# A change to a kernel

A Trainium2 kernel in Tile for eight cores. Each change is traced through the code before it is run; then its result is given, and at the end why.

## The inputs

From the reference program:

~~~python
kernel_name = 'mk_macaron_d1_jaxref_r8_800db0'
~~~

The reference program's inputs, by name, type and shape, before any split over the cores:

~~~text
L0_attn_x: bfloat16 [1, 2048, 128]
L0_attn_Wq: bfloat16 [128, 128]
L0_attn_Wk: bfloat16 [128, 128]
L0_attn_Wv: bfloat16 [128, 128]
L0_attn_Wo: bfloat16 [128, 128]
L0_attn_gn_weight: bfloat16 [128]
L0_attn_gn_bias: bfloat16 [128]
L0_ffn_Wqkv: bfloat16 [6, 128, 3072]
L0_ffn_q_scale: bfloat16 [6, 64]
L0_ffn_k_scale: bfloat16 [6, 64]
L0_ffn_Wo: bfloat16 [6, 1024, 128]
L0_ffn_ln_g: bfloat16 [6, 128]
L0_ffn_ln_b: bfloat16 [6, 128]
L0_ffn_W1: bfloat16 [6, 128, 682]
L0_ffn_b1: bfloat16 [6, 682]
L0_ffn_W2: bfloat16 [6, 341, 128]
L0_ffn_b2: bfloat16 [6, 128]
~~~

## The kernel

This version passes the check below. Parts that the changes do not touch are left out, as marked.

~~~python
import math
from contextlib import ExitStack
import ml_dtypes
import numpy as np
import concourse.bass as bass
import concourse.tile as tile
from concourse import mybir
F32 = mybir.dt.float32
BF = mybir.dt.bfloat16
ALU = mybir.AluOpType
ACT = mybir.ActivationFunctionType
AX = mybir.AxisListType
DEP = 6
OWN = 256
TK = 288
TX = 289
LNEXP = "natural_log_exp_and_others"
NEG = -1.0e30
def input_shard_spec():
    return {}
def _consts():
    bf = ml_dtypes.bfloat16
# ... lines 23 to 30 left out
    tabs = np.tile(tabs, (1, 4, 1)).transpose(1, 0, 2)
# ... lines 32 to 60 left out
    c["mb"] = np.tile(mb, (4, 1)).astype(bf)
    ohq = np.tile(np.eye(32), (4, 8))
# ... lines 63 to 67 left out
    m0 = np.stack([np.tile(mb, (4, 1))] * 8)
# ... lines 69 to 77 left out
    D = np.zeros((128, 8, 128))
# ... lines 79 to 93 left out
    c["rw"] = rw.astype(np.float32)
    return c
class K:
    def __init__(self, tc, ins, outs, es, pid, safe):
        self.tc, self.ins, self.outs, self.pid, self.safe = tc, ins, outs, pid, safe
        self.nc = tc.nc
        ep = es.enter_context
        self.cp = ep(tc.tile_pool(name="cp" + "s" * safe, bufs=1))
        self.wp = ep(tc.tile_pool(name="wp" + "s" * safe, bufs=1))
        self.wk = ep(tc.tile_pool(name="wk" + "s" * safe, bufs=1))
        self.w1 = ep(tc.tile_pool(name="w1" + "s" * safe, bufs=1))
        self.st = ep(tc.tile_pool(name="st" + "s" * safe, bufs=1))
        self.w2 = ep(tc.tile_pool(name="w2" + "s" * safe, bufs=2))
        self.pm = ep(tc.tile_pool(name="pm" + "s" * safe, bufs=2, space=bass.MemoryType.PSUM))
        self.psim = ep(tc.tile_pool(name="psim" + "s" * safe, bufs=1, space=bass.MemoryType.PSUM))
        self.pre = None
        self.gelus = []
    def px(self, s, shape, dt=F32):
        return self.pm.tile(shape, dt, name=f"px{s}", tag=f"px{s}")
    def sb(self, i, shape, dt=F32):
        return self.psim.tile(shape, dt, name=f"S{i}", tag=f"S{i}")
    def load_consts(self):
        nc, cp = self.nc, self.cp
        pid = self.pid
        C = _consts()
        self.c = {}
        ins = self.ins
        x = ins["L0_attn_x"]
        xr = x[0]
        self.xin = cp.tile([128, 3, 128], BF, name="xin")
        ho = ((pid + 7) % 8) * 256 + 223
        nc.sync.dma_start(out=self.xin[0:33, 0, :], in_=xr[bass.ds(ho, 33), :])
        for i in range(2):
            nc.sync.dma_start(out=self.xin[:, 1 + i, :], in_=xr[bass.ds(pid * 256 + 128 * i, 128), :])
        def pack(keys, q, core=False):
            arrs = [C[k] for k in keys]
# ... lines 130 to 135 left out
            t = cp.tile([128, flat.shape[-1]], dt, name="k_" + keys[0])
# ... lines 137 to 147 left out
        q = nc.scalar
        pack(["ident", "mean", "cmb"], nc.sync)
        if self.safe:
            pack(["identf"], nc.sync)
        pack(["flag", "rw"], q, True)
        rows = self.wk.tile([14, 128], BF, name="rows", tag="P0")
        q.dma_start(out=rows[0:6, :], in_=ins["L0_ffn_ln_g"][:, :])
        q.dma_start(out=rows[6:12, :], in_=ins["L0_ffn_ln_b"][:, :])
        q.dma_start(out=rows[12:13, :], in_=ins["L0_attn_gn_weight"][:].rearrange("(o f) -> o f", o=1))
        q.dma_start(out=rows[13:14, :], in_=ins["L0_attn_gn_bias"][:].rearrange("(o f) -> o f", o=1))
        qs = self.wk.tile([6, 2, 64], BF, name="qs", tag="U1")
        for k, name in enumerate(("q", "k")):
            q.dma_start(out=qs[:, k, :], in_=ins[f"L0_ffn_{name}_scale"][:, :])
        self.qs = qs
        pack(["tabs"], q)
        self.first = self.load_w(0)
        q = nc.sync
        pack(["oh", "eb", "mb", "ohq", "d2", "e2"], q)
        pack(["m0", "onesrow"], q, True)
        self.rest = [
            lambda: pack(["dec", "qdec", "kdec"], nc.sync),
            lambda: pack(([] if self.safe else ["identf"]) + ["hm", "hmp", "b16", "cm"], nc.sync),
        ]
        b2r = cp.tile([65, 2, 128], BF, name="b2r")
        b1r = cp.tile([65, 2, 2, 342], BF, name="b1r")
        nc.gpsimd.memset(b1r[:], 0.0)
        for i in range(2):
            q.dma_start(
                out=b1r[0:65:32, i, :, 0:341], in_=ins["L0_ffn_b1"][3 * i : 3 * i + 3, :].rearrange("o (t c) -> o t c", t=2)
            )
            q.dma_start(out=b2r[0:65:32, i, :], in_=ins["L0_ffn_b2"][3 * i : 3 * i + 3, :])
        self.rows, self.b1r, self.b2r = rows, b1r, b2r
        self.eps = cp.tile([128, 1], F32, name="eps")
        nc.vector.memset(self.eps[:], 1e-5)
        self.seen = cp.tile([128, 256], F32, name="seen")
        nc.gpsimd.memset(self.seen[:], 0.0)
        self.ones1 = cp.tile([128, 1], F32, name="ones1")
        nc.vector.memset(self.ones1[:], 1.0)
        self.lnb = cp.tile([128, 1], F32, name="lnb")
        nc.vector.memset(self.lnb[:], 10.0 * math.log(2.0))
    def small_params(self):
        nc, cp = self.nc, self.cp
        ps = self.px(1, [128, 64], BF)
        idn = self.c["ident"]
        rep = self.wk.tile([6, 2, 2, 4, 32], BF, name="rep", tag="U0")
        for k in range(2):
            nc.vector.tensor_copy(
                rep[:, k], self.qs[:, k, :].rearrange("l (t d) -> l t d", t=2).unsqueeze(2).to_broadcast([6, 2, 4, 32])
            )
        self.after(nc.tensor.transpose(ps[:, 0:14], self.rows[:], idn[0:14, 0:14]), self.varmm)
        for i in range(4):
            t = nc.tensor.transpose(
                ps[:, 20 + 6 * i : 26 + 6 * i], rep[:, i // 2, i % 2].rearrange("l r d -> l (r d)"), idn[0:6, 0:6]
            )
            self.after(t, self.varmm)
        self.col = cp.tile([128, 44], F32, name="col")
        nc.vector.tensor_copy(self.col[:, 0:14], ps[:, 0:14])
        nc.vector.tensor_copy(self.col[:, 20:44], ps[:, 20:44])
        self.lnbb = cp.tile([128, 6], BF, name="lnbb")
        nc.vector.tensor_copy(self.lnbb[:], ps[:, 6:12])
        self.gnb = cp.tile([128, 1], BF, name="gnb")
        nc.vector.tensor_copy(self.gnb[:], ps[:, 13:14])
    def load_w(self, l):
        nc, ins = self.nc, self.ins
        W = {}
        W["raw"] = raw = self.st.tile([128, 2048], BF, name="wqkr", tag="wqkr")
        if l == 0:
            nc.sync.dma_start(out=raw[:], in_=ins["L0_ffn_Wqkv"][l, :, 0:2048])
        W["v"] = self.st.tile([128, 1024], BF, name="wv", tag="wv")
        nc.sync.dma_start(out=W["v"][:], in_=ins["L0_ffn_Wqkv"][l, :, 2048:3072])
        W["o"] = self.st.tile([128, 8, 128], BF, name="wo", tag="wo")
        nc.sync.dma_start(out=W["o"][:], in_=ins["L0_ffn_Wo"][l].rearrange("(c p) f -> p c f", p=128))
        W["qk"] = self.wp.tile([128, 2048], BF, name=f"wqk{l}")
        if l:
            nc.sync.dma_start(out=raw[:], in_=ins["L0_ffn_Wqkv"][l, :, 0:2048])
        W["w1"] = self.wp.tile([128, 2, 342], BF, name=f"w1{l}")
        nc.gpsimd.memset(W["w1"][:, :, 341:342], 0.0)
        nc.sync.dma_start(out=W["w1"][:, :, 0:341], in_=ins["L0_ffn_W1"][l].rearrange("p (t c) -> p t c", t=2))
        W["w2"] = self.wp.tile([114, 3, 128], BF, name=f"w2{l}")
        nc.gpsimd.memset(W["w2"][:, 2, :], 0.0)
        nc.sync.dma_start(out=W["w2"][:, 0:2, :], in_=ins["L0_ffn_W2"][l, 0:228, :].rearrange("(c p) f -> p c f", p=114))
        nc.sync.dma_start(out=W["w2"][0:113, 2, :], in_=ins["L0_ffn_W2"][l, 228:341, :])
        return W
    def order_qk(self, l, W):
        nc = self.nc
        src = W["raw"][:].rearrange("p (k a h t d) -> p k t a h d", k=2, a=4, h=4, t=2)
        dst = W["qk"][:].rearrange("p (k a t h d) -> p k t a h d", k=2, a=4, t=2, h=4)
        for k in (1, 0):
            for t in range(2):
                i = (nc.gpsimd if l else nc.vector).tensor_copy(dst[:, k, t], src[:, k, t])
                if l or not k:
                    self.after(i, self.came if l else self.xs0)
    def tables(self, l, W):
        nc = self.nc
        tabs = self.c["tabs"]
        t8 = self.wp.tile([128, 2, 2, 2, TK], BF, name=f"t8{l}")
        for k in (1, 0):
            ca, sb_ = 20 + 12 * k + l, 26 + 12 * k + l
            for i, (tab, col, neg) in enumerate(((0, ca, 1.0), (1, sb_, -1.0), (0, sb_, 1.0), (1, ca, 1.0))):
                j = nc.gpsimd.tensor_scalar(
                    t8[:, k, i % 2, i // 2, :], tabs[:, 2 * k + tab, :], self.col[:, col : col + 1], neg, ALU.mult, ALU.mult
                )
                if l:
                    self.after(j, self.came)
        W["t8"] = t8
    def prep_v(self, l, W, pt, late):
        nc = self.nc
        for p in range(8):
            t = nc.tensor.transpose(pt[:, 128 * p : 128 * p + 128], W["v"][:, 128 * p : 128 * p + 128], self.c["ident"][:])
            if l == 0:
                self.after(t, self.varmm)
        W["vt"] = wvt = self.w1.tile([128, 1024], BF, name="wvt", tag="wvt")
        i = nc.scalar.activation(wvt[:], pt[:], ACT.Copy)
        if late is not None:
            self.after(i, late)
        W["M"] = self.wp.tile([128, 16, 128], BF, name=f"M{l}")
    def prep_b1(self, l, W, banks, late, behind=None):
        nc = self.nc
        b0 = 32 * (l % 3)
        one = self.c["onesrow"][b0 : b0 + 1, 1, 0:1]
        for u in range(2):
            o, br = banks[u][b0 : b0 + 1, :], self.b1r[b0 : b0 + 1, l // 3, u, :]
            mm = nc.tensor.matmul(
                o, lhsT=self.lnbb[:, l : l + 1], rhs=W["w1"][:, u, :], start=True, stop=False, tile_position=(0, b0),
                skip_group_check=True,
            )
            if behind is not None:
                self.after(mm, behind)
            nc.tensor.matmul(o, lhsT=one, rhs=br, start=False, stop=True, tile_position=(b0, b0), skip_group_check=True)
            self.after(nc.scalar.activation(br, o, ACT.Copy), late)
        nc.gpsimd.tensor_scalar(W["w1"][:], W["w1"][:], self.col[:, l : l + 1], None, ALU.mult)
    def prep_m(self, W, n, bank, behind, late, dve=False):
        nc = self.nc
        half, e = n // 2, n % 2
        for i in range(4):
            p = 4 * half + i
            mm = nc.tensor.matmul(
                bank[:, 128 * i : 128 * i + 128],
                lhsT=W["vt"][64 * e : 64 * e + 64, 128 * p : 128 * p + 128],
                rhs=W["o"][64 * e : 64 * e + 64, p, :],
                start=True, stop=True, tile_position=(64 * e, 0),
            )
            if behind is not None:
                self.after(mm, behind)
        dst = W["M"][:].rearrange("p (a b) f -> p b a f", b=2)[:, e, 4 * half : 4 * half + 4, :]
        src = bank[:].rearrange("p (a f) -> p a f", f=128)
        i = nc.vector.tensor_copy(dst, src) if dve else nc.scalar.activation(dst, src, ACT.Copy)
        if late is not None:
            self.after(i, late)
    def lnexp(self):
        if self.pre is not None and not self.gelus:
            return
        i = self.nc.scalar.preload_act_table_set(LNEXP)
        for g in self.gelus:
            self.after(i, g)
        self.pre, self.gelus = i, []
    def after(self, i, j):
        self.tc.add_manual_dep(
            i.ins, j.ins.name, mybir.DependencyInfo(mybir.DependencyClass.NoSync, mybir.DependencyReason.DATA), reason="order"
        )
    def sync(self, i, j):
        self.tc.add_manual_dep(
            i.ins, j.ins.name, mybir.DependencyInfo(mybir.DependencyClass.Sync, mybir.DependencyReason.DATA), reason="group"
        )
    def tact(self, *a, **k):
        i = self.nc.scalar.activation(*a, **k)
        if self.pre is not None:
            self.after(i, self.pre)
        return i
    def busy(self, bank, n, behind, w=512):
        for i in range(n):
            mm = self.nc.tensor.matmul(
                bank if w < 512 else bank[:], lhsT=self.c["ident"][:],
                rhs=self.c["tabs"][:, 0:2, 0:256] if w == 512 else self.c["ident"][:, 0:w], start=True, stop=True, skip_group_check=True,
            )
            if behind is not None:
                self.after(mm, behind)
        return mm
    def ln_rstd(self, s, xc, n, rstd):
        nc = self.nc
        sq = self.wk.tile([128, TX], BF, name="lnsq", tag=f"lnsq{s}")
        nc.scalar.activation(sq[:, 0:n], xc[:, 0:n], ACT.Square)
        var = self.px(s, [128, n])
        self.varmm = nc.tensor.matmul(var[:], lhsT=self.c["mean"][:], rhs=sq[:, 0:n], start=True, stop=True)
        self.tact(var[:], var[:], ACT.Ln, bias=self.eps[:])
        return self.tact(rstd[:, 0:n], var[:], ACT.Exp, scale=-0.5)
    NK = (160, 128)
    K0 = (0, 160)
    XH = (34, 2)
    def attn(self, W, own=None, nxt=None):
        nc, c = self.nc, self.c
        X = self.X
        wq = W["qk"][:].rearrange("p (k g t m) -> p k g t m", k=2, g=4, t=2)
        t8 = W["t8"]
        xs = self.xs
        if xs is None:
            xs = self.w2.tile([128, TK], BF, name="xs", tag="xs")
        KR = self.wk.tile([128, 2, 4, TK], BF, name="KR", tag="KR")
        d = [dict(), dict()]
        banks = {(0, 1): ("S0", "S1", "S2"), (1, 1): ("S3", "px1"), (1, 0): ("S0", "S1"), (0, 0): ("S2", "S3")}
        def shift(s):
            if self.xs is not None:
                return
            n, k0 = self.NK[s], self.K0[s]
            nc.vector.tensor_copy(xs[0:64, k0 : k0 + n], X[s][0:64, 2 : 2 + n])
            i = nc.vector.tensor_copy(xs[64:128, k0 : k0 + n], X[s][64:128, 1 : 1 + n])
            if s == 0:
                self.xs0 = i
        def keysT(s):
            px = self.px(s, [128, 2, 128], BF)
            for i in range(4):
                nc.tensor.transpose(
                    px[64 * (i % 2) : 64 * (i % 2) + 64, i // 2, :], xs[:, 128 * s + 32 * i : 128 * s + 32 * i + 64], c["ident"][:],
                    tile_position=(0, 64 * (i % 2)),
                )
            Xw = self.wk.tile([128, 2, 128], BF, name="Xw", tag=f"Xw{s}")
            d[s]["Xw"] = Xw
            return nc.vector.tensor_copy(Xw[:], px[:])
        def span(s, k):
            return (self.K0[s], self.NK[s]) if k else (32 + 128 * s, 128)
        def proj(s, k):
            p0, n = span(s, k)
            qb = self.wk.tile([128, 8, n], BF, name="qb", tag=f"qb{s}{k}")
            sq = self.wk.tile([128, 8, n], BF, name="sq", tag=f"sq{s}{k}")
            if k:
                d[s]["ss"] = self.px(s, [128, self.NK[s]])
            per = 512 // n
            for b, tag in enumerate(banks[s, k]):
                cs = list(range(per * b, min(8, per * b + per)))
                ps = (self.pm if tag[0] == "p" else self.psim).tile([128, len(cs), n], F32, name=tag, tag=tag)
                for j, cc in enumerate(cs):
                    d[s]["pjmm"] = nc.tensor.matmul(ps[:, j, :], lhsT=wq[:, k, cc % 4, cc // 4], rhs=xs[:, p0 : p0 + n], start=True, stop=True)
                if (s, k, b) in ((0, 1, 1), (0, 0, 1)):
                    nc.vector.tensor_copy(qb[:, cs[0] : cs[-1] + 1, :], ps[:])
                else:
                    d[s]["qbi", k] = nc.scalar.activation(qb[:, cs[0] : cs[-1] + 1, :], ps[:], ACT.Copy)
            d[s]["qb", k], d[s]["sq", k] = qb, sq
        def squares(s, k):
            p0, n = span(s, k)
            qb, sq, ss = d[s]["qb", k], d[s]["sq", k], d[s]["ss"]
            for t in range(2):
                sl = slice(4 * t, 4 * t + 4)
                if k:
                    nc.scalar.activation(sq[:, sl, :], qb[:, sl, :], ACT.Square)
                else:
                    (nc.vector if s or t else nc.gpsimd).tensor_tensor(sq[:, sl, :], qb[:, sl, :], qb[:, sl, :], ALU.mult)
                for g in range(4):
                    o = self.NK[s] - n
                    mm = nc.tensor.matmul(
                        ss[32 * g : 32 * g + 32, o : o + n], lhsT=c["oh"][:, k, :], rhs=sq[:, 4 * t + g, :],
                        start=(k == 1 and t == 0), stop=(k == 0 and t == 1), tile_position=(0, 32 * g), skip_group_check=True,
                    )
                    if s == 0 and k == 0:
                        d[0].setdefault("ssmm", []).append(mm)
                    d[s]["sslast"] = mm
        def rot(s, k):
            p0, n = span(s, k)
            qb = d[s]["qb", k][:].rearrange("p (t g) n -> p t g n", t=2)
            if k:
                ma = KR[:, :, :, p0 : p0 + n]
            else:
                QR = self.wk.tile([128, 2, 4, 128], BF, name="QR", tag=f"QR{s}")
                d[s]["QR"] = QR
                ma = QR[:]
            mb = self.w1.tile([128, 2, 4, n], BF, name="mb", tag=f"mb{s}{k}")
            shp = [128, 2, 4, n]
            i = nc.vector.tensor_tensor(ma, qb, t8[:, k, 0, :, p0 : p0 + n].unsqueeze(2).to_broadcast(shp), ALU.mult)
            if s:
                self.after(i, self.xs0)
            d[s]["mb", k] = nc.vector.tensor_tensor(mb[:], qb[:, ::-1], t8[:, k, 1, :, p0 : p0 + n].unsqueeze(2).to_broadcast(shp), ALU.mult)
            e0 = nc.vector if s == 0 and k == 0 else nc.gpsimd
            e1 = nc.gpsimd if s == 0 and k == 1 else nc.vector
            d[s]["ma", k] = ma
            def add():
                for t, eng in ((0, e0), (1, e1)):
                    i = eng.tensor_tensor(ma[:, t], ma[:, t], mb[:, t], ALU.add)
                return i
            if s or k:
                add()
            return add
        def rnorm(s, ks):
            n = self.NK[s]
            sc = self.w2.tile([128, n], F32, name="ssc", tag=f"ssc{s}")
# ... lines 431 to 434 left out
            rT = self.w2.tile([128, n], BF, name="rT", tag=f"rT{s}")
# ... lines 436 to 440 left out
        def norm(s, k):
# ... lines 442 to 444 left out
            bcs = self.wk.tile([128, 4, n], BF, name="bcs", tag=f"bcs{s}{k}")
            pb = []
            for i in range(2):
                t = d[s].pop("pb0", None) if (s, k, i) == (1, 0, 0) else None
                if t is None:
                    t = self.sb(i, [128, 2, n]) if (s, k) == (1, 0) else self.px(s, [128, 2, n])
                pb.append(t)
            for j in range(2):
                for b in range(2):
                    r = slice(64 * b, 64 * b + 64)
                    d[s]["pb", k] = nc.tensor.matmul(
                        pb[b][:, j, :], lhsT=c["eb"][r, k, j, :], rhs=rT[r, o : o + n], start=True, stop=True,
                        tile_position=(64 * b, 0),
                    )
            if (s, k) == (1, 0):
                for i in d[0]["ssmm"]:
                    self.after(i, d[1]["pb", 0])
            for b in range(2):
                i = nc.scalar.activation(bcs[:, 2 * b : 2 * b + 2, :], pb[b][:], ACT.Copy)
                if (s, k) == (0, 1):
                    self.after(i, self.rTB)
                    last = i
                if k == 0:
                    d[s]["bcs0"] = i
                if (s, k) == (1, 0):
                    self.after(d[0]["bcs1"], i)
# ... lines 471 to 477 left out
        def bank(s, i, shape):
            return self.sb(i % 4, shape) if s else self.px(i % 4 // 2, shape)
        def sim(s):
            S = [bank(s, h, [128, 256]) for h in range(4)]
            for wi in range(2):
                for h in range(4):
                    r = slice(32 * h, 32 * h + 32)
                    i = nc.tensor.matmul(
                        S[h][:, 128 * wi : 128 * wi + 128], lhsT=c["m0" if s == 0 and wi == 0 else "mb"][r, :], rhs=c["ohq"][r, 0:128],
                        start=(wi == 0), stop=False, tile_position=(32 * h, 0), skip_group_check=True,
                    )
            d[s]["S"] = S
        def sim2(s, wi, behind=None):
            QR, S = d[s]["QR"], d[s]["S"]
            for wi in (wi,):
                for g in range(4):
                    for t in range(2):
                        for par in range(2):
                            i = 2 * wi + par
                            for h in range(4):
# ... lines 498 to 505 left out
                                if behind is not None:
                                    self.after(mm, behind)
            return mm
        def soft(s):
            S = d[s]["S"]
            P = self.wk.tile([128, 4, 256], BF, name="P", tag=f"P{s}")
# ... lines 512 to 515 left out
            for h in range(4):
                i = nc.tensor.matmul(
                    den[32 * h : 32 * h + 32, :], lhsT=c["d2"][:], rhs=P[:, h, :], start=True, stop=True, tile_position=(0, 32 * h)
                )
                self.sync(i, e)
            d[s]["den"] = i
            ld = self.wk.tile([128, 256], F32, name="ld", tag=f"ld{s}")
            self.tact(ld[:], den[:], ACT.Ln)
            rd = self.wk.tile([128, 256], BF, name="rd", tag=f"rd{s}")
            d[s]["rdi"] = self.tact(rd[:], ld[:], ACT.Exp, scale=-1.0)
            nc.gpsimd.tensor_tensor(ld[:], ld[:], ld[:], ALU.mult)
            nc.gpsimd.tensor_tensor(self.seen[:], self.seen[:], ld[:], ALU.add)
            d[s].update(P=P, rd=rd)
        def spread(s, behind=None):
# ... lines 530 to 539 left out
            d[s].update(pd=pd, spread=mm)
            return mm
        def pnorm(s):
            P, pd = d[s]["P"], d[s]["pd"]
            for h2 in range(2):
                nc.vector.tensor_tensor(P[:, 2 * h2 : 2 * h2 + 2, :], P[:, 2 * h2 : 2 * h2 + 2, :], pd[h2][:], ALU.mult)
        def pv(s):
            P, Xw = d[s]["P"], d[s]["Xw"]
            U = self.wk.tile([128, 4, 4, 4, 32], BF, name="U", tag=f"U{s}")
# ... lines 549 to 568 left out
        def mout(s):
            U = d[s]["U"]
            po = bank(s, 7, [128, 4, 128])
            if s and nxt is None:
                self.busy(po, 2, d[0]["spread"])
            po = po[:, 0, :].rearrange("p (a b) -> p a b", a=4)
            for w in (slice(0, 4),) if s else (slice(0, 2), slice(2, 4)):
                for g in range(4):
                    for h in range(4):
                        mm = nc.tensor.matmul(
                            po[:, w], lhsT=W["M"][:, 4 * g + h, :], rhs=U[:, w, h, g, :],
                            start=(h == 0 and g == 0 and w.start == 0), stop=(h == 3 and g == 3), skip_group_check=True,
                        )
                        if s:
                            self.after(mm, d[0]["spread"] if 4 * g + h < 6 else d[0]["pv"])
            d[s]["mout"] = self.moutmm = mm
            po = po.rearrange("p a b -> p (a b)")
            if s:
                own = X[s][:, self.XH[s] : self.XH[s] + 128]
                nc.vector.tensor_tensor(own, po, own, ALU.add)
            else:
                self.po0 = po
        shift(0)
        if own is not None:
            self.order_qk(0, W)
        proj(0, 1)
        shift(1)
        proj(1, 1)
        squares(0, 1)
        rot(0, 1)
        proj(1, 0)
        rnorm(0, (1,))
        squares(1, 1)
        rot(1, 1)
        squares(1, 0)
        rnorm(1, (0, 1))
        norm(0, 1)
        proj(0, 0)
        if self.second:
            d[1]["pb0"] = self.sb(0, [128, 2, 128])
            self.busy(d[1]["pb0"][:, 0, 0:64], 14, d[0]["pjmm"], 64)
            self.busy(d[1]["pb0"][:, 0, 0:64], 24, d[1]["sslast"], 64)
        rot(1, 0)
        squares(0, 0)
        add = rot(0, 0)
        last = d[0]["qbi", 0]
        if own is not None:
            self.prep_m(W, 3, self.sb(3, [128, 512]), None, last)
        if nxt is not None and own is None:
            self.prep_v(*nxt, self.sb(0, [128, 1024], BF), last)
        norm(1, 1)
        rnorm(0, (0,))
        norm(1, 0)
        self.after(d[1]["n", 0, 0], d[0]["mx"])
        self.after(d[0]["n", 1, 128], d[1]["n", 0, 0])
        self.after(d[0]["mb", 0], d[0]["n", 1, 128])
        add()
        norm(0, 0)
        self.after(d[0]["n", 1, 0], d[0]["n", 0, 0])
        if own is not None:
            self.prep_v(*nxt, self.sb(2, [128, 1024], BF), d[1]["bcs0"])
            self.prep_b1(0, W, [self.sb(3, [128, 342]) for u in range(2)], d[1]["bcs0"], d[1]["pb", 0])
        if nxt is not None:
            self.prep_b1(*nxt, [self.px(1, [128, 342]) for u in range(2)], d[0]["bcs0"])
        sim(1)
        sim2(1, 0)
        sim2(1, 1)
        self.after(keysT(1), d[0]["n", 1, 0])
        keysT(0)
        soft(1)
        sim(0)
        i = sim2(0, 0, d[1]["den"])
        spread(1, sim2(0, 1))
        pnorm(1)
        d[1]["pu"] = bank(1, 3, [128, 4, 128])
        self.busy(d[1]["pu"], 2, d[1]["spread"])
        soft(0)
        pv(1)
        spread(0)
        if nxt is not None:
            for n in range(3):
                self.prep_m(nxt[1], n, self.sb(n, [128, 512]), d[0]["spread"], d[1]["uevac"])
        pnorm(0)
        pv(0)
        mout(1)
        self.recv()
        mout(0)
        if nxt is not None:
            self.prep_m(nxt[1], 3, self.sb(0, [128, 512]), d[0]["mout"], d[0]["uevac"])
    def recv(self):
        nc = self.nc
        hg = self.w2.tile([128, 8, 34], F32, name="hg", tag="hg")
        self.gather(hg, self.X[1][:, 96:130])
        self.halo = hg[:, bass.ds((self.pid + 7) % 8, 1), :].rearrange("p o f -> p (o f)")
        self.came = nc.gpsimd.tensor_scalar(self.X[0][:, 0:34], self.halo, self.c["flag"][:], None, ALU.mult)
    def ffn(self, W, l, x0=None, hook=None):
        nxt, xni = l + 1 < DEP, None
# ... lines 666 to 668 left out
        def head(s):
            n = self.XH[s] + 127
            xs = self.w2.tile([128, n], BF, name="xs2", tag=f"xs2{s}")
# ... lines 672 to 682 left out
            else:
# ... lines 684 to 688 left out
                self.after(i1, self.h1)
                nc.gpsimd.tensor_copy(X[1][:, 0:2], X[0][:, 160:162])
            if s and x0 is not None:
                for u in range(2):
# ... lines 693 to 696 left out
                    self.after(j, i1)
            xc = self.px(s, [128, 512])
            if s == 0:
                self.busy(xc, 2, self.moutmm)
            xc = xc[:, 0:n]
            self.xcmm = nc.tensor.matmul(xc[:], lhsT=c["cmb"][:], rhs=xs[:], start=True, stop=True)
            rstd = self.w1.tile([128, TX], F32, name="rstd", tag=f"rstd{s}")
            d[s + 2] = self.ln_rstd(s, xc, n, rstd)
            xn = self.wk.tile([128, n], BF, name="xn", tag=f"xn{s}")
# ... lines 706 to 708 left out
        def up(s):
            n = self.XH[s] + 127
            xn = d[s]
            hh = self.wk.tile([114, 3, n], BF, name="hh", tag=f"hh{s}")
            pp = [None, None]
            for u in (1, 0):
                pp[u] = self.sb(2 * s + u, [114, 3, n])
                for i in range(3):
                    mm = nc.tensor.matmul(
                        pp[u][:, i, :], lhsT=self.b1r[b0 : b0 + 1, l // 3, u, 114 * i : 114 * i + 114],
                        rhs=c["onesrow"][b0 : b0 + 1, s, 0:n], start=(i == 0), stop=False, tile_position=(b0, 0), skip_group_check=True,
                    )
                    self.after(mm, self.xcmm if (s, u) == (0, 1) else self.varmm)
            for u in (1, 0):
                for i in range(3):
                    nc.tensor.matmul(
                        pp[u][:, i, :], lhsT=W["w1"][:, u, 114 * i : 114 * i + 114], rhs=xn[:], start=False, stop=(i == 2),
                        skip_group_check=True,
                    )
            ge = self.wk.tile([114, 3, n], BF, name="ge", tag=f"ge{s}")
            gi = nc.scalar.activation(ge[:], pp[1][:], ACT.Gelu)
            for i in d[2:]:
                self.after(gi, i)
            self.gelus.append(gi)
            nc.vector.tensor_tensor(hh[:], pp[0][:], ge[:], ALU.mult)
            d[s] = hh
        def down(s):
            n = self.XH[s] + 127
            hh = d[s]
            po = self.px(s, [128, n])
            nc.tensor.matmul(
                po[:], lhsT=self.b2r[b0 : b0 + 1, l // 3, :], rhs=c["onesrow"][b0 : b0 + 1, s, 0:n], start=True, stop=False,
# ... lines 741 to 744 left out
            if nxt:
                k, k0 = self.NK[s], self.K0[s]
                nc.vector.tensor_tensor(self.xs[0:64, k0 : k0 + k], po[0:64, 1 : 1 + k], X[s][0:64, 2 : 2 + k], ALU.add)
                self.xs0 = nc.vector.tensor_tensor(
                    self.xs[64:128, k0 : k0 + k], po[64:128, 0:k], X[s][64:128, 1 : 1 + k], ALU.add
                )
            adds.append((po, X[s][:, 1 : 1 + n]))
        def downc(s):
            hh, o = d[s], self.XH[s] - 1
            for i in range(3):
                nc.tensor.matmul(zc[s][:], lhsT=self.w2c[:, i, :], rhs=hh[:, i, o : o + 128], start=False, stop=(i == 2), skip_group_check=True)
        if x0 is not None:
            hb = self.cp.tile([128, 2, 128], BF, name="hb")
# ... lines 758 to 762 left out
        for s in range(2):
            up(s)
            if x0 is not None:
                zc[s] = self.px(s, [128, 128])
                nc.tensor.matmul(zc[s][:], lhsT=c["cmb"][:], rhs=hb[:, s, :], start=True, stop=False, skip_group_check=True)
                nc.tensor.matmul(
# ... lines 769 to 775 left out
        if nxt:
            self.xs = self.w2.tile([128, TK], BF, name="xs", tag="xs")
        for s in range(2):
            down(s)
        for po, xx in adds:
            i = nc.vector.tensor_tensor(xx, po[:], xx, ALU.add)
            if nxt:
                self.after(i, self.xs0)
        if x0 is not None:
            return zc
    def retention(self, zc, x0):
        nc, c, cp, X = self.nc, self.c, self.cp, self.X
        wt = self.wt
        z = cp.tile([128, 256], BF, name="z")
        qT = cp.tile([128, 2, 128], BF, name="r_qT")
        kT = cp.tile([128, 2, 128], BF, name="r_kT")
        qe = cp.tile([128, 2, 2, 128], BF, name="r_qe")
        qd = cp.tile([128, 256], BF, name="r_qd")
        kn = cp.tile([128, 2, 128], BF, name="r_kn")
        vn = cp.tile([128, 2, 128], BF, name="r_vn")
        ve = cp.tile([128, 2, 2, 128], BF, name="r_ve")
        nc.gpsimd.memset(ve[:], 0.0)
        pq = []
        for s in range(2):
            sl = slice(128 * s, 128 * s + 128)
            rstd = self.w1.tile([128, TX], F32, name="rstd", tag=f"rstd{s}")
            self.ln_rstd(s, zc[s], 128, rstd)
            nc.vector.tensor_tensor(z[:, sl], zc[s][:], rstd[:, 0:128], ALU.mult)
        for s in range(2):
            sl = slice(128 * s, 128 * s + 128)
            pk = self.sb(s, [128, 256])
            nc.tensor.matmul(pk[:], lhsT=z[:, sl], rhs=wt[:, 1:3, :], start=True, stop=True)
            nc.vector.tensor_tensor(kn[:, s, :], pk[:, 0:128], c["kdec"][:, s, :], ALU.mult)
            nc.scalar.activation(vn[:, s, :], pk[:, 128:256], ACT.Copy)
            pq.append(self.sb(2 + s, [128, 2, 128]))
            for i in range(2):
                nc.tensor.matmul(pq[s][:, i, :], lhsT=wt[:, i, :], rhs=z[:, sl], start=True, stop=True)
            nc.scalar.activation(kT[:, s, :], pq[s][:, 1, :], ACT.Copy)
        hmb = c["hm"][:].unsqueeze(2).to_broadcast([128, 8, 16])
        pS = self.sb(0, [128, 128])
        for s in range(2):
            nc.tensor.matmul(pS[:], lhsT=kn[:, s, :], rhs=vn[:, s, :], start=(s == 0), stop=(s == 1))
        Sm = cp.tile([128, 8, 16], F32, name="r_Sm")
        nc.vector.tensor_tensor(Sm[:], pS[:].rearrange("p (h e) -> p h e", e=16), hmb, ALU.mult)
        Sl = cp.tile([128, 16], F32, name="r_Sl")
# ... lines 821 to 827 left out
        Sg = cp.tile([128, 8, 16], F32, name="r_Sg")
        self.gather(Sg, Sl[:])
        for s in range(2):
            nc.gpsimd.tensor_tensor(qd[:, 128 * s : 128 * s + 128], qT[:, s, :], c["qdec"][:, 128 * s : 128 * s + 128], ALU.mult)
            v = vn[:, s, :].rearrange("p (j e d) -> p e j d", j=4, e=2)
            for e in range(2):
                nc.gpsimd.tensor_copy(ve[:, s, e, :].rearrange("p (j e d) -> p e j d", j=4, e=2)[:, e], v[:, e])
        A = [self.wk.tile([128, 2, 2, 2, 128], BF, name=f"r_A{i}", tag=("qb00", "qb10")[i]) for i in range(2)]
        py = self.sb(1, [128, 256])
        for j in range(4):
            pa = self.px(j % 2, [128, 2, 2, 128])
            r = slice(32 * j, 32 * j + 32)
            for s in range(2):
                nc.tensor.matmul(pa[:, s], lhsT=kT[r, s, :], rhs=qe[r, s], start=True, stop=True, tile_position=(32 * j, 0))
            de = c["dec"][:, 2 * j : 2 * j + 2, :].unsqueeze(1).to_broadcast([128, 2, 2, 128])
            if j % 2:
                raw = self.wk.tile([128, 2, 2, 128], BF, name="r_raw", tag=f"U{j // 2}")
                nc.scalar.activation(raw[:], pa[:], ACT.Copy)
                nc.vector.tensor_tensor(A[j // 2][:, j % 2], raw[:], de, ALU.mult)
            else:
                nc.vector.tensor_tensor(A[j // 2][:, j % 2], pa[:], de, ALU.mult)
        p0 = self.sb(2, [128, 128])
        nc.tensor.matmul(p0[:], lhsT=kn[:, 0, :], rhs=vn[:, 0, :], start=True, stop=True)
        S0 = cp.tile([128, 8, 16], BF, name="r_S0")
# ... lines 852 to 863 left out
        Sw = cp.tile([128, 8, 16], F32, name="r_Sw")
        nc.vector.tensor_tensor(Sw[:], Sg[:], c["rw"][:].unsqueeze(2).to_broadcast([128, 8, 16]), ALU.mult)
        Si = cp.tile([128, 16], F32, name="r_Si")
        nc.vector.tensor_reduce(Si[:], Sw[:].rearrange("p r e -> p e r"), AX.X, ALU.add)
        Sb = cp.tile([128, 8, 16], BF, name="r_Sb")
        nc.vector.tensor_tensor(Sb[:], hmb, Si[:].unsqueeze(1).to_broadcast([128, 8, 16]), ALU.mult)
        nc.tensor.matmul(py[:], lhsT=Sb[:].rearrange("p h e -> p (h e)"), rhs=qd[:], start=False, stop=True, skip_group_check=True)
        ys = cp.tile([128, 256], BF, name="r_ys")
        st = cp.tile([128, 2], F32, name="r_st")
        nc.scalar.activation(ys[:], py[:], ACT.Square, accum_out=st[:, 1:2])
        nc.vector.tensor_reduce(st[:, 0:1], py[:], AX.X, ALU.add)
        sg = cp.tile([128, 8, 2], F32, name="r_sg")
        self.gather(sg, st[:])
        for s in range(2):
            t = cp.tile([128, 128], F32, name=f"r_t{s}")
            o = x0[:, 33 + 128 * s : 161 + 128 * s]
            nc.gpsimd.tensor_scalar(t[:], X[s][:, self.XH[s] : self.XH[s] + 128], 0.5, self.gnc[:], ALU.mult, ALU.add)
            nc.gpsimd.tensor_tensor(o, o, t[:], ALU.add)
        xc = [self.px(s, [128, 128]) for s in range(2)]
        for s in range(2):
            nc.tensor.matmul(
                xc[s][:], lhsT=c["cm"][:], rhs=x0[:, 33 + 128 * s : 161 + 128 * s], start=True, stop=False, skip_group_check=True
            )
        pz = self.sb(0, [128, 128])
        pz = pz[:, 0:16].rearrange("p (r e) -> p r e", e=2)
        nc.tensor.matmul(pz.rearrange("p r e -> p (r e)"), lhsT=c["b16"][:], rhs=sg[:].rearrange("p r e -> p (r e)"), start=True, stop=True)
        mv = cp.tile([128, 5], F32, name="r_mv")
# ... lines 891 to 894 left out
        yn = cp.tile([128, 256], BF, name="r_yn")
# ... lines 896 to 899 left out
        for s in (1, 0):
            rstd = self.w1.tile([128, TX], F32, name="rstd", tag=f"rstd{s}")
# ... lines 902 to 906 left out
        nc.vector.tensor_copy(X[1][:, 0:2], X[0][:, 160:162])
        pr = self.sb(2, [128, 256])
        nc.tensor.matmul(pr[:], lhsT=self.wos[:, 0, :], rhs=yn[:], start=True, stop=True)
        nc.vector.tensor_tensor(x0[:, 33:TX], pr[:], x0[:, 33:TX], ALU.add)
    def gather(self, dst, src):
        with self.tc.collective(replica_groups=[list(range(8))], shared_outs=[dst[:]], sems=1) as cc:
            (recv,) = cc.sems
            cc.remote_dma_broadcast_einops(dst[:], src, remote_sem=recv, repeat="R p f -> S p R f")
            cc.wait_inc(recv, 16, acquire=[dst[:]])
    def stack(self, Ws, first, x0=None):
        self.xs = None
        self.second = not first
        for l in range(DEP):
            if first and l + 1 < DEP:
                Ws.append(self.load_w(l + 1))
            self.lnexp()
            if first and l == 0:
                self.tables(0, Ws[0])
            more = first and l + 1 < DEP
            self.attn(Ws[l], first and l == 0 or None, (l + 1, Ws[l + 1]) if more else None)
            if first and l + 1 < DEP:
                self.order_qk(l + 1, Ws[l + 1])
                self.tables(l + 1, Ws[l + 1])
            hook = None
            if first and l == 0:
# ... lines 932 to 936 left out
            if first and l + 2 == DEP:
                hook = lambda late: self.centre_w2(Ws[DEP - 1], late)
            zc = self.ffn(Ws[l], l, x0 if l + 1 == DEP else None, hook)
        return zc
    def less_max(self, s, S):
        nc = self.nc
        idf = self.c["identf"]
        a = self.wk.tile([128, 256], F32, name="sfa", tag="sfa")
        nc.vector.tensor_copy(a[:], S[:])
        for wi in range(2):
            cs = slice(128 * wi, 128 * wi + 128)
            pt = self.px(s, [128, 128])
            nc.tensor.transpose(pt[:], a[:, cs], idf[:])
            m = self.wk.tile([128, 2], F32, name="sfm", tag="sfm")
            nc.vector.tensor_reduce(m[:], pt[:].rearrange("c (w k) -> c w k", w=2), AX.X, ALU.max)
            mw = self.wk.tile([128, 2, 64], F32, name="sfw", tag="sfw")
            nc.vector.tensor_copy(mw[:], m[:].unsqueeze(2).to_broadcast([128, 2, 64]))
            pm = self.px(s, [128, 128])
            nc.tensor.transpose(pm[:], mw[:].rearrange("c w k -> c (w k)"), idf[:])
            nc.vector.tensor_tensor(a[:, cs], a[:, cs], pm[:], ALU.subtract)
        return a[:]
    def late_loads(self):
        nc, cp = self.nc, self.cp
        for f in self.rest:
            f()
        wr = cp.tile([128, 4, 128], BF, name="wr")
        for i, k in enumerate("qkvo"):
            nc.sync.dma_start(out=wr[:, i, :], in_=self.ins["L0_attn_W" + k][:, :])
        self.wr = wr
    def late_work(self, late):
        nc, cp = self.nc, self.cp
        pw = self.px(0, [128, 4, 128], BF)
        for i in range(4):
            nc.tensor.transpose(pw[:, i, :], self.wr[:, i, :], self.c["ident"][:])
        self.wt = cp.tile([128, 4, 128], BF, name="wt")
        self.after(nc.vector.tensor_copy(self.wt[:], pw[:]), late)
        self.wos = cp.tile([128, 2, 128], BF, name="wos")
        nc.vector.tensor_scalar(self.wos[:, 0, :], self.wt[:, 3, :], self.col[:, 12:13], None, ALU.mult)
        pc = self.px(0, [128, 129])
        nc.tensor.matmul(pc[:, 128:129], lhsT=self.wt[:, 3, :], rhs=self.gnb[:], start=True, stop=True)
        self.gnc = cp.tile([128, 1], F32, name="gnc")
        self.after(nc.vector.tensor_copy(self.gnc[:], pc[:, 128:129]), late)
    def centred(self, src, dst, f, name, late, b=0):
        nc = self.nc
        m = self.cp.tile([128, 2], F32, name="m_" + name)
        n = src.shape[0]
        mm = m[b : b + n, :]
        self.after(nc.vector.tensor_reduce(mm[:, 0:1], src, AX.X, ALU.add), late)
        nc.gpsimd.tensor_scalar(mm[:, 1:2], mm[:, 0:1], -1.0 / 128, None, ALU.mult)
        nc.gpsimd.tensor_scalar(dst, src, mm[:, 1:2], f, ALU.add, ALU.mult)
    def centre_w2(self, W, late):
        cp = self.cp
        self.w2c = cp.tile([114, 3, 128], BF, name="w2c")
        for i in range(3):
            self.centred(W["w2"][:, i, :], self.w2c[:, i, :], 0.5, f"w2{i}", late)
        self.b2c = cp.tile([65, 128], BF, name="b2c")
        self.centred(self.b2r[64:65, 1, :], self.b2c[64:65, :], 0.5, "b2", late, 64)
    def merge(self, x0):
        nc = self.nc
        for i in range(2):
            o = x0[:, 33 + 128 * i : 161 + 128 * i]
            nc.vector.scalar_tensor_tensor(o, self.X[i][:, self.XH[i] : self.XH[i] + 128], 0.5, o, ALU.mult, ALU.add)
    def run(self, flag):
        nc, cp = self.nc, self.cp
        self.load_consts()
        c = self.c
        Ws = [self.first]
        x0 = cp.tile([128, TX], F32, name="x0")
        self.X = [cp.tile([128, 34 + 128], F32, name="xA"), cp.tile([128, 2 + 128], F32, name="xB")]
        for t in self.X:
            nc.gpsimd.memset(t[:], 0.0)
        px = self.px(0, [128, 512], BF)
        nc.tensor.transpose(px[:, 0:33], self.xin[0:33, 0, :], c["ident"][0:33, 0:33])
        for i in range(2):
            nc.tensor.transpose(px[:, 64 + 128 * i : 192 + 128 * i], self.xin[:, 1 + i, :], c["ident"][:])
        xb = cp.tile([128, TX], BF, name="xb")
        nc.vector.tensor_copy(xb[:, 0:33], px[:, 0:33])
        nc.vector.tensor_copy(xb[:, 33:TX], px[:, 64:320])
        xc = self.px(0, [128, TX])
        nc.tensor.matmul(xc[:], lhsT=c["cmb"][:], rhs=xb[:], start=True, stop=True)
        self.lnexp()
        rstd = self.w1.tile([128, TX], F32, name="rstd", tag="rstd0")
        r = self.ln_rstd(0, xc, TX, rstd)
        self.prep_v(0, Ws[0], self.px(1, [128, 1024], BF), r)
        self.small_params()
        for n in range(3):
            self.prep_m(Ws[0], n, self.px(0, [128, 512]) if n == 2 else self.sb(2 + n, [128, 512]), None, None, n == 2)
        self.busy(self.sb(3, [128, 128])[:], 20, None, 128)
        XA, XB = self.X
        nc.vector.scalar_tensor_tensor(XA[:, 1:34], xc[:, 0:33], c["flag"][:], rstd[:, 0:33], ALU.mult, ALU.mult)
        nc.vector.tensor_tensor(XA[:, 34:162], xc[:, 33:161], rstd[:, 33:161], ALU.mult)
        self.came = nc.vector.tensor_tensor(XB[:, 1:130], xc[:, 160:TX], rstd[:, 160:TX], ALU.mult)
        self.after(nc.gpsimd.tensor_copy(x0[:, 33:TX], xb[:, 33:TX]), self.came)
        zc = self.stack(Ws, True, x0)
        self.lnexp()
        self.retention(zc, x0)
        self.stack(Ws, False)
        self.merge(x0)
        pf = self.px(0, [128, 2, 128])
        for i in range(2):
            nc.tensor.transpose(pf[:, i, :], x0[:, 33 + 128 * i : 161 + 128 * i], c["identf"][:])
        yo = cp.tile([128, 257], BF, name="yo")
        top = cp.tile([128, 1], F32, name="top")
        nc.vector.tensor_scalar(self.seen[:], self.seen[:], 1600.0, None, ALU.is_le)
        nc.vector.tensor_reduce(top[:], self.seen[:], AX.X, ALU.min)
        nc.vector.tensor_scalar(yo[:, 256:257], top[:], -1.0, 1.0, ALU.mult, ALU.add)
        nc.vector.tensor_copy(yo[:, 0:256], pf[:].rearrange("p a b -> p (a b)"))
        yg = cp.tile([128, 8, 257], BF, name="yg")
        self.gather(yg, yo[:])
        out = self.outs[0][0].rearrange("(r i p) f -> i p r f", r=8, i=2)
        for i, q in enumerate((nc.sync, nc.scalar)):
            q.dma_start(out=out[i], in_=yg[:, :, 128 * i : 128 * i + 128])
        if self.safe:
            return
        bad = cp.tile([128, 1], F32, name="bad")
        nc.vector.tensor_reduce(bad[:], yg[:, :, 256:257].rearrange("p r o -> p (r o)"), AX.X, ALU.add)
        pb = self.px(0, [1, 1])
        nc.tensor.matmul(pb[:], lhsT=bad[:], rhs=self.ones1[:], start=True, stop=True)
        nc.vector.tensor_scalar(flag[:], pb[:], 0.0, None, ALU.is_gt)
def kernel(tc, ins, outs):
    nc = tc.nc
    pid = nc.partition_id()
    with ExitStack() as keep:
        pool = keep.enter_context(tc.tile_pool(name="keep", bufs=1))
        flag = pool.tile([1, 1], mybir.dt.int32, name="flag")
        with ExitStack() as es:
            K(tc, ins, outs, es, pid, False).run(flag)
        again = nc.values_load(flag[0:1, 0:1], min_val=0, max_val=1)
        with tc.If(again > 0):
            with ExitStack() as es:
                K(tc, ins, outs, es, pid, True).run(None)
~~~

## The check

Each version is built for the chip and then run in the instruction-level simulator with its race detector on. The run must end, and the outputs must be finite and agree with the reference within bounds. A version can fail by a data race, a semaphore race, a deadlock, NaN or inf, wrong values, a read of memory that it has not written, or a refusal by the build. The simulator fills memory that was never written with NaN and refuses most reads of bytes that still belong to an earlier tile. Tile gives a tile its slot at its first write; tiles of one tag take their slots in the order in which the code first writes them, while other ready work may be reordered; a deadlock over slots is found when the kernel is built.

## Change 1, to the kernel above

~~~diff
--- before.py
+++ after.py
@@ -170,9 +170,9 @@
         ]
         b2r = cp.tile([65, 2, 128], BF, name="b2r")
         b1r = cp.tile([65, 2, 2, 342], BF, name="b1r")
-        nc.gpsimd.memset(b1r[:], 0.0)
+        nc.gpsimd.memset(b1r[:, :, :, 341:342], 0.0)
         for i in range(2):
-            q.dma_start(
+            nc.gpsimd.dma_start(
                 out=b1r[0:65:32, i, :, 0:341], in_=ins["L0_ffn_b1"][3 * i : 3 * i + 3, :].rearrange("o (t c) -> o t c", t=2)
             )
             q.dma_start(out=b2r[0:65:32, i, :], in_=ins["L0_ffn_b2"][3 * i : 3 * i + 3, :])
@@ -222,7 +222,7 @@
             nc.sync.dma_start(out=raw[:], in_=ins["L0_ffn_Wqkv"][l, :, 0:2048])
         W["w1"] = self.wp.tile([128, 2, 342], BF, name=f"w1{l}")
         nc.gpsimd.memset(W["w1"][:, :, 341:342], 0.0)
-        nc.sync.dma_start(out=W["w1"][:, :, 0:341], in_=ins["L0_ffn_W1"][l].rearrange("p (t c) -> p t c", t=2))
+        (nc.sync if l else nc.gpsimd).dma_start(out=W["w1"][:, :, 0:341], in_=ins["L0_ffn_W1"][l].rearrange("p (t c) -> p t c", t=2))
         W["w2"] = self.wp.tile([114, 3, 128], BF, name=f"w2{l}")
         nc.gpsimd.memset(W["w2"][:, 2, :], 0.0)
         nc.sync.dma_start(out=W["w2"][:, 0:2, :], in_=ins["L0_ffn_W2"][l, 0:228, :].rearrange("(c p) f -> p c f", p=114))
@@ -236,7 +236,7 @@
             for t in range(2):
                 i = (nc.gpsimd if l else nc.vector).tensor_copy(dst[:, k, t], src[:, k, t])
                 if l or not k:
-                    self.after(i, self.came if l else self.xs0)
+                    self.after(i, self.came if l else self.xs1)
     def tables(self, l, W):
         nc = self.nc
         tabs = self.c["tabs"]
@@ -294,6 +294,7 @@
         i = nc.vector.tensor_copy(dst, src) if dve else nc.scalar.activation(dst, src, ACT.Copy)
         if late is not None:
             self.after(i, late)
+        return i
     def lnexp(self):
         if self.pre is not None and not self.gelus:
             return
@@ -353,6 +354,8 @@
             i = nc.vector.tensor_copy(xs[64:128, k0 : k0 + n], X[s][64:128, 1 : 1 + n])
             if s == 0:
                 self.xs0 = i
+            else:
+                self.xs1 = i
         def keysT(s):
             px = self.px(s, [128, 2, 128], BF)
             for i in range(4):
@@ -589,10 +592,12 @@
             else:
                 self.po0 = po
         shift(0)
+        shift(1)
         if own is not None:
             self.order_qk(0, W)
+            for i in self.mlate:
+                self.after(i, self.xs1)
         proj(0, 1)
-        shift(1)
         proj(1, 1)
         squares(0, 1)
         rot(0, 1)
@@ -627,7 +632,6 @@
         self.after(d[0]["n", 1, 0], d[0]["n", 0, 0])
         if own is not None:
             self.prep_v(*nxt, self.sb(2, [128, 1024], BF), d[1]["bcs0"])
-            self.prep_b1(0, W, [self.sb(3, [128, 342]) for u in range(2)], d[1]["bcs0"], d[1]["pb", 0])
         if nxt is not None:
             self.prep_b1(*nxt, [self.px(1, [128, 342]) for u in range(2)], d[0]["bcs0"])
         sim(1)
@@ -1019,9 +1023,13 @@
         r = self.ln_rstd(0, xc, TX, rstd)
         self.prep_v(0, Ws[0], self.px(1, [128, 1024], BF), r)
         self.small_params()
+        self.busy(self.sb(3, [128, 128])[:], 20, None, 128)
+        self.prep_b1(0, Ws[0], [self.sb(u, [128, 342]) for u in range(2)], r)
+        self.mlate = []
         for n in range(3):
-            self.prep_m(Ws[0], n, self.px(0, [128, 512]) if n == 2 else self.sb(2 + n, [128, 512]), None, None, n == 2)
-        self.busy(self.sb(3, [128, 128])[:], 20, None, 128)
+            i = self.prep_m(Ws[0], n, self.px(0, [128, 512]) if n == 2 else self.sb(2 + n, [128, 512]), None, None, n > 0)
+            if n:
+                self.mlate.append(i)
         XA, XB = self.X
         nc.vector.scalar_tensor_tensor(XA[:, 1:34], xc[:, 0:33], c["flag"][:], rstd[:, 0:33], ALU.mult, ALU.mult)
         nc.vector.tensor_tensor(XA[:, 34:162], xc[:, 33:161], rstd[:, 33:161], ALU.mult)
~~~

### Trace

1. Hunks in order.
 - `load_consts`: the memset of `b1r` shrinks to column 341, and the `b1` load moves from the sync queue to gpsimd.
 - `load_w`: the W1 load for l = 0 moves to gpsimd.
 - `order_qk`: the gate for l = 0 becomes `self.xs1`.
 - `prep_m`: it returns its evacuation instruction.
 - `shift`: `self.xs1` is recorded for s = 1.
 - `attn` head: `shift(1)` moves before `order_qk`, and the `mlate` copies are ordered after `xs1`.
 - `attn` middle: `prep_b1(0, ...)` on tag S3 is removed.
 - `run`: `busy` on S3 moves up, `prep_b1` is added on S0 and S1, and `prep_m` n = 1 evacuates on VectorE instead of ScalarE.

2. Bytes of `b1r`, shape [65, 2, 2, 342]. The DMA writes partitions 0, 32 and 64, for i = 0 and 1, both t, columns 0:341. The memset writes column 341 on all 65 partitions. Partitions 1..31 and 33..63 now stay unwritten in columns 0:341. Is one of them read? `prep_b1` reads `self.b1r[b0 : b0 + 1, l // 3, u, :]` with `b0 = 32 * (l % 3)`, so rows 0, 32, 64 for l = 0, 1, 2 and the same for 3, 4, 5. `up` reads `self.b1r[b0 : b0 + 1, ...]`; the assignment of `b0` in `ffn` is left out, but the operand's row must match what `prep_b1` wrote at that name. Each printed single-row read over 342 columns is covered by DMA plus memset. Memset and DMA touch disjoint columns, and readers of either are tracked by Tile.

3. The gpsimd DMAs. Is the queue legal for them? The Trainium skill, on DMA, lets GpSimd issue plain copies with software-made descriptors, and forbids only the transpose form. Both copies are plain, SBUF destinations, three partitions in dim 0 with step 32, and 128 partitions for W1. The 2x341 runs give 256 short writes for W1, small. Neither waits on anything traced later. Completion reaches readers through Tile's semaphores, and queue order is not relied on.

4. `prep_b1(0, Ws[0], ...)` in `run`. Producers of each operand:
 - `self.lnbb` and `self.col` are written by `small_params()`, called on the line before `busy`.
 - `c["onesrow"]` comes from `pack(["m0", "onesrow"], q, True)` in `load_consts`.
 - `self.b1r` is set there too; `W["w1"]` comes from `load_w(0)`.
 - `r` is the Exp returned by `ln_rstd`, a ScalarE instruction, and the gated `nc.scalar.activation(br, o, ACT.Copy)` sits on the same engine.
 `behind` defaults to None and is tested before use. The outputs are `banks[u][0:1, :]`, 342 fp32 = 1368 bytes, inside a bank.
 The first matmul has `start=True`, the second adds on the same columns, so the group is closed in its own bank; u = 0 is on S0 and u = 1 on S1. The second matmul reads `br` before the copy overwrites it: a recorded write after read. The gpsimd scaling of `W["w1"]` follows the two matmul reads in code order, so the bias product uses unscaled W1 and `up` later uses the scaled one, once only since the old call is gone.

5. Does removing the old `prep_b1` leave a reader without data, or a second scaling? For l = 0 there remains one call; the next layers come through `prep_b1(*nxt, ...)`. In the second stack `own` and `nxt` are None, and the earlier results persist in the pools. No dictionary entry was set by the removed line, and `d[1]["pb", 0]` still has its use in `norm`.

6. Slots of psim, one buffer per tag. First writes:
 - S0: `prep_b1` u = 0, then `proj(0,1)` b = 0. S1: u = 1, then `proj(0,1)` b = 1.
 - S2: `prep_m` n = 0, then `proj(0,1)` b = 2.
 - S3: `busy`, `prep_m` n = 1, `proj(1,1)` b = 0; later `prep_m` n = 3 and `sim(1)`.
 S0 and S1 are freed by ScalarE copies behind `r`, which needs only `var`. `busy` needs `ident` and its tile has no reader, so S3 frees after 20 matmuls. S3 for `prep_m` n = 1 frees after its VectorE copy, now behind `xs1`.

7. Backward edges. `self.after(i, self.xs1)` makes an instruction traced in `run` depend on one traced later in `attn`. Is there a path from that copy back to `xs1`? `xs1` reads X[1], columns 1:129 and 2:130, and writes the fresh `xs` tile, columns 160:288. X[1] is written by the memset and by `self.came`, which reads `xc` and `rstd`. `rstd` comes from `var`. None of these reads `W["M"]` or needs S3.
 The px0 tag with two buffers: `px` (slot 0), `xc` (slot 1), `var` after `px` is released by the `xb` copies, `prep_m` n = 2 after `var` or `xc` is released, then `ss` of `proj(0,1)`. `var` is released after `r`; `xc` after `came`. Neither needs the n = 2 copy. The n = 2 copy waits for `xs1` while holding one slot; `ss` takes the other, and even if it had to wait, `xs1` is before it in the chain. No cycle.

8. Are those edges sound without a semaphore? They are VectorE to VectorE: n = 1 and n = 2 have `dve` True (`n > 0`), and `mlate` holds exactly n = 1 and 2; `xs1` is a VectorE copy. They express preference only; no data rides on them. `W["M"]` readers in `mout` are traced after the copies, so they get tracked edges. VectorE reading fp32 PSUM and writing bf16 SBUF is the form n = 2 used already, and by the PSUM page VectorE may read PSUM at any dtype; a matmul and the copy in one bank are ordered by the data dependency.

9. `order_qk(0, W)` needs `self.xs1`. `self.xs = None` in `stack`, so `shift(1)` does not return early at l = 0 and sets it before the call. In layers l > 0, `self.came` is chosen and `xs1` is not consulted. `mlate` is read only under `own is not None`, i.e. first stack, l = 0, after `run` filled it; the safe object fills its own.
 The k = 1 copies for l = 0 stay ungated, so `proj(0,1)` gets its weights; k = 0 copies wait for `xs1`, which needs no weights.

10. `shift(1)` ahead of `proj(0,1)` in the second stack reads X[1] columns 1:130. Column 1 comes from `nc.vector.tensor_copy(X[1][:, 0:2], X[0][:, 160:162])` in `retention`, traced earlier; the rest are written in lines partly left out there, also earlier. Within `attn`, nothing between old and new place writes X[1], so the values read are equal.

11. The sync queue with W1 gone from it: `load_w(1)` issues `wo`, which waits for `prep_m` n = 3 to finish with the old tile. That needs S3 from `proj(1,1)`, which needs `xs1` and the n = 1 copy; no later sync load feeds these. No hang.

12. Weighing. No finding stands. The riskiest new access is the row read of the mostly unwritten `b1r`, closed by the load `out=b1r[0:65:32, i, :, 0:341]` with the column 341 memset. Next is the backward edge to `xs1`, closed by the acyclic chain through `came`. The left-out line setting `b0` in `ffn` is the residual doubt. The forecast is a pass.

Verdict before the run: it passes the check (chance of passing: 84 in 100).

### Result

The version passed the check.

## Why change 1 passed

A near version read memory that it had not written, or went out of bounds:

~~~text
concourse.bass_interp.WorkerFailure: Worker process crashed during simulation: 1 (exit code 1), 2 (exit code 1), 3 (exit code 1), 4 (exit code 1), 5 (exit code 1), 6 (exit code 1), 7 (exit code 1), 8 (exit code 1)
Worker 1 raised RuntimeError: Attempt to read data for sbuf tensor wqk0_153 (id: 16) accessed memory that's uninitialized
(The other workers' errors are in this exception's `raised`, and on stderr.)
~~~

From that version to this one:

~~~diff
--- before.py
+++ after.py
@@ -593,5 +593,4 @@
                 self.po0 = po
         shift(0)
-        proj(0, 1)
         shift(1)
         if own is not None:
@@ -599,4 +598,5 @@
             for i in self.mlate:
                 self.after(i, self.xs1)
+        proj(0, 1)
         proj(1, 1)
         squares(0, 1)
~~~

The change could most easily have broken the place of `self.order_qk(0, W)`. For layer 0 this call alone fills `W["qk"]`, and `proj(0, 1)` reads those bytes as `lhsT=wq[:, k, cc % 4, cc // 4]`. The k = 0 copies now take `self.xs1`, so `shift(1)` has to be called before `order_qk`. The passing order is `shift(0)`, `shift(1)`, `order_qk(0, W)`, `proj(0, 1)`.

The near version called `proj(0, 1)` straight after `shift(0)`, ahead of the copies. Its message names `wqk0_153`, uninitialised; `wqk0` is the tile `name=f"wqk{l}"` for l = 0. The first reader was likely the first matmul of `proj(0, 1)`, since the message does not name the instruction. The differing lines move only that call. Dependencies follow the order in which the code traces accesses, so a read traced first does not wait for the later write.

The kernel before the change was protected by calling `order_qk(0, W)` before `proj(0, 1)`, with `shift(1)` after. Here the k = 1 copies are ungated and precede the read, and the gated k = 0 copies precede `proj(1, 0)`. The rule comes from the code's order and the message.

On a chip. No chip run of this version is shown, and a pass in the simulator leaves that open.

The trace in hindsight. The forecast was right. Step 9 comes nearest: the ungated k = 1 copies mean that "`proj(0,1)` gets its weights", though it does not say that the calls' order secures this. Step 12 ranked the `b1r` rows as riskiest instead.

Step 7 is false: "`xs1` reads X[1], columns 1:129 and 2:130". `xs1` is only the second copy, on partitions 64:128, which reads 1:129. Step 11 is false: "That needs S3 from `proj(1,1)`". Between them `proj(0, 0)` b = 1 takes S3, so `prep_m` n = 3 waits for that tile, which step 6 also leaves out of its S3 list.

The pass settles the doubt about the left-out `b0` in `ffn` and the acyclic edges to `xs1`. Steps 2 and 10 rested in part on left-out lines.

To carry over. When calls are reordered so that a new ordering handle such as `xs1` exists in time, check that each consumer is still traced after the call that first writes its tile, here `order_qk(0, W)` before `proj(0, 1)`.
